# A change to a kernel

A Trainium2 kernel in Tile. Each change is traced through the code before it is run; then its result is given, and at the end why.

## The inputs

The reference program's inputs, by name, type and shape:

~~~text
L0_attn_a_x: float32 [2, 2048, 512]
L0_attn_a_W_rvk: float32 [1536, 512]
L0_attn_a_W_out: float32 [512, 512]
L0_attn_a_time_decay: float32 [512]
L0_attn_a_time_first: float32 [512]
L0_attn_b_in_proj_w: float32 [2048, 512]
L0_attn_b_conv_w: float32 [1024, 1, 4]
L0_attn_b_conv_b: float32 [1024]
L0_attn_b_x_proj_w: float32 [160, 1024]
L0_attn_b_dt_proj_w: float32 [1024, 128]
L0_attn_b_dt_proj_b: float32 [1024]
L0_attn_b_A_log: float32 [1024, 16]
L0_attn_b_D_param: float32 [1024]
L0_attn_b_out_proj_w: float32 [512, 1024]
L0_ffn_lut: float32 [16]
L0_ffn_gate_idx: int32 [1376, 512]
L0_ffn_up_idx: int32 [1376, 512]
L0_ffn_down_idx: int32 [512, 1376]
~~~

## The kernel

This version passes the check below.

~~~python
from contextlib import ExitStack
import concourse.bass as bass
import concourse.tile as tile
from concourse import mybir
from concourse.masks import make_identity
from concourse._compat import with_exitstack
F32 = mybir.dt.float32
I32 = mybir.dt.int32
AF = mybir.ActivationFunctionType
ALU = mybir.AluOpType
PSUM = bass.MemoryType.PSUM
DRAM = bass.MemoryType.DRAM
P = 128
NTOK = 4096
SEQ = 2048
C = 512
KC = C // P
FF = 1376
NF = (FF + P - 1) // P
NLUT = 16
DI = 1024
ND = DI // P
NS = 16
RK = 128
KCONV = 4
EPS = 1e-5
TA = 512
TB = 256
SLOTS = 32
NQ = NS // 4
TINY = 1e27
HUGE = 1e30
def rows(i):
    return min(P, FF - i * P)
class Line:
    def __init__(self):
        self.items = []
    def at(self, t, fn, *args):
        self.items.append((t, len(self.items), fn, args))
    def emit(self):
        for _, _, fn, args in sorted(self.items, key=lambda item: item[:2]):
            fn(*args)
@with_exitstack
def block_kernel(ctx: ExitStack, tc: tile.TileContext, a: dict, out: bass.AP):
    nc = tc.nc
    V, S, G, PE = nc.vector, nc.scalar, nc.gpsimd, nc.tensor
    const = ctx.enter_context(tc.tile_pool(name="const", bufs=1))
    dram = ctx.enter_context(tc.tile_pool(name="dram", bufs=1, space=DRAM))
    ident = const.tile([P, P], F32, name="ident")
    make_identity(nc, ident)
    mhalf = const.tile([P, 4], F32, name="mhalf")
    G.memset(mhalf, -0.5)
    lut = const.tile([P, NLUT], F32, name="lut")
    nc.sync.dma_start(lut, a["lut"].partition_broadcast(P))
    wff = [dram.tile([P, 3 * C], F32, name=f"wff{i}") for i in range(NF)]
    x1d = [dram.tile([TA, C], F32, name=f"x1d{i}") for i in range(NTOK // TA)]
    def layernorm_T(xt, n, xnT, small, new_xn, trp):
        st = small.tile([P, n, 6], F32, tag="st", name="st")
        mv = small.tile([P, n, 2], F32, tag="mv", name="mv")
        rs = small.tile([P, n, 1], F32, tag="rs", name="rs")
        for j in range(n):
            V.bn_stats(st[:, j, :], xt(j))
            V.bn_aggr(mv[:, j, :], st[:, j, :])
        G.tensor_scalar(rs, mv[:, :, 1:2], EPS, None, ALU.add)
        G.tensor_tensor(rs[:, :, 0], rs[:, :, 0], mhalf[:, :n], ALU.pow)
        for j in range(n):
            xn = new_xn()
            V.tensor_scalar(xn, xt(j), mv[:, j, 0:1], rs[:, j, :], ALU.subtract, ALU.mult)
            tr = trp.tile([P, KC, P], F32, tag="mm", name="tr")
            for k in range(KC):
                PE.transpose(tr[:, k, :], xn[:, k * P : (k + 1) * P], ident)
            S.copy(xnT[:, :, j * P : (j + 1) * P], tr)
    with ExitStack() as pa:
        wpool = pa.enter_context(tc.tile_pool(name="a_w", bufs=1))
        xp = pa.enter_context(tc.tile_pool(name="a_x", bufs=2))
        xnp = pa.enter_context(tc.tile_pool(name="a_xn", bufs=2))
        small = pa.enter_context(tc.tile_pool(name="a_small", bufs=2))
        carp = pa.enter_context(tc.tile_pool(name="a_car", bufs=2))
        wk = pa.enter_context(tc.tile_pool(name="a_wk", bufs=11))
        lp = pa.enter_context(tc.tile_pool(name="a_lut", bufs=1))
        mmp = pa.enter_context(tc.tile_pool(name="a_mm", bufs=5, space=PSUM))
        lkp = pa.enter_context(tc.tile_pool(name="a_lk", bufs=3, space=PSUM))
        wcol = wpool.tile([P, KC], F32, name="wcol")
        ucol = wpool.tile([P, KC], F32, name="ucol")
        nc.sync.dma_start(wcol, a["time_decay"])
        nc.sync.dma_start(ucol, a["time_first"])
        S.activation(wcol, wcol, AF.Exp)
        V.tensor_scalar(wcol, wcol, -1.0, None, ALU.mult)
        wu = wpool.tile([P, KC], F32, name="wu")
        nwu = wpool.tile([P, KC], F32, name="nwu")
        V.tensor_tensor(wu, wcol, ucol, ALU.add)
        V.tensor_scalar(nwu, wu, -1.0, None, ALU.mult)
        wrvk = wpool.tile([P, KC, 3 * C], F32, name="wrvk")
        wout = wpool.tile([P, KC, C], F32, name="wout")
        def load_x(i):
            xt = xp.tile([P, TA // P, C], F32, tag="x", name="x")
            nc.sync.dma_start(
                xt, a["x"][i * TA : (i + 1) * TA, :].rearrange("(j p) c -> p j c", p=P)
            )
            return xt
        first = load_x(0)
        for k in range(KC):
            nc.sync.dma_start(wrvk[:, k, :], a["w_rvk"][k * P : (k + 1) * P, :])
        nc.sync.dma_start(wout, a["w_out"].rearrange("(k p) d -> p k d", p=P))
        poly = wpool.tile([P, NLUT], I32, name="poly")
        V.tensor_copy(poly, lut.bitcast(I32))
        for k in range(4):
            half = poly.rearrange("p (a t b) -> p a t b", t=2, b=1 << k)
            V.tensor_tensor(half[:, :, 1, :], half[:, :, 1, :], half[:, :, 0, :], ALU.bitwise_xor)
        def lookup(i):
            def it(name, bufs=1):
                return lp.tile([P, 3 * C], I32, tag=name, name=name, bufs=bufs)
            ix = it("ix", 2)
            nc.sync.dma_start(ix, a["idx"][i])
            m = [it(f"m{k}") for k in range(4)]
            for k in range(4):
                V.tensor_scalar(m[k], ix, 31 - k, 31, ALU.logical_shift_left,
                                ALU.arith_shift_right)
            m01 = it("m01")
            V.tensor_tensor(m01, m[0], m[1], ALU.bitwise_and)
            def low(to, hi):
                c = [poly[:, 4 * hi + i : 4 * hi + i + 1] for i in range(4)]
                V.tensor_scalar(to, m[0], c[1], c[0], ALU.bitwise_and, ALU.bitwise_xor)
                V.scalar_tensor_tensor(to, m[1], c[2], to, ALU.bitwise_and, ALU.bitwise_xor)
                V.scalar_tensor_tensor(to, m01, c[3], to, ALU.bitwise_and, ALU.bitwise_xor)
            g, t = it("g"), it("t", 2)
            low(t, 3)
            V.tensor_tensor(t, t, m[2], ALU.bitwise_and)
            low(g, 2)
            V.tensor_tensor(t, t, g, ALU.bitwise_xor)
            V.tensor_tensor(t, t, m[3], ALU.bitwise_and)
            low(g, 1)
            V.tensor_tensor(g, g, m[2], ALU.bitwise_and)
            V.tensor_tensor(t, t, g, ALU.bitwise_xor)
            low(g, 0)
            V.tensor_tensor(t, t, g, ALU.bitwise_xor)
            nc.sync.dma_start(wff[i], t.bitcast(F32))
        BF16 = mybir.dt.bfloat16
        rest = wpool.tile([P, NLUT], F32, name="rest")
        wide = wpool.tile([P, NLUT], F32, name="wide")
        V.tensor_copy(rest, lut)
        pieces = wpool.tile([P, 3, NLUT, P], BF16, name="pieces")
        for q in range(3):
            piece = wpool.tile([P, NLUT], BF16, name=f"piece{q}")
            V.tensor_copy(piece, rest)
            V.tensor_copy(wide, piece)
            V.tensor_tensor(rest, rest, wide, ALU.subtract)
            for j in range(NLUT):
                S.activation(pieces[:, q, j, :], ident, AF.Copy, scale=wide[:, j : j + 1])
        def lookup_pe(i):
            ix = lp.tile([P, 3 * C], I32, tag="ix", name="ix", bufs=2)
            nc.sync.dma_start(ix, a["idx"][i])
            ixb = lp.tile([P, 3 * C], BF16, tag="ixb", name="ixb", bufs=1)
            S.copy(ixb, ix)
            w = [lkp.tile([P, C], F32, tag="lk", name="lk") for _ in range(3)]
            for j in range(NLUT):
                one = lp.tile([P, 3 * C], BF16, tag="one", name="one", bufs=3)
                V.tensor_scalar(one, ixb, float(j), None, ALU.is_equal)
                for q in range(3):
                    for b in range(3):
                        PE.matmul(w[b], lhsT=pieces[:, q, j, :], rhs=one[:, b * C : (b + 1) * C],
                                  start=(j == 0 and q == 0), stop=(j == NLUT - 1 and q == 2))
            t = lp.tile([P, 3 * C], I32, tag="t", name="t", bufs=2)
            for b in range(3):
                S.copy(t.bitcast(F32)[:, b * C : (b + 1) * C], w[b])
            nc.sync.dma_start(wff[i], t.bitcast(F32))
        nchunk = NTOK // TA
        car = None
        for ci in range(nchunk):
            xt = first if ci == 0 else load_x(ci)
            xnT = xp.tile([P, KC, TA], F32, tag="xnT", name="xnT")
            layernorm_T(lambda j: xt[:, j, :], TA // P, xnT, small,
                        lambda: xnp.tile([P, C], F32, tag="xn", name="xn"), mmp)
            yT = xp.tile([P, KC, TA], F32, tag="yT", name="yT", bufs=1)
            for c in range(KC):
                def proj(which):
                    ps = mmp.tile([P, TA], F32, tag="mm", name="ps")
                    lo = which * C + c * P
                    for k in range(KC):
                        PE.matmul(ps, lhsT=wrvk[:, k, lo : lo + P], rhs=xnT[:, k, :],
                                  start=(k == 0), stop=(k == KC - 1))
                    return ps
                def t(name):
                    return wk.tile([P, TA], F32, tag="wk", name=name)
                k_ps, r_ps, v_ps = proj(2), proj(0), proj(1)
                w1 = wcol[:, c : c + 1]
                er = t("er")
                S.activation(er, r_ps, AF.Exp, scale=-1.0)
                st3 = wk.tile([P, 3, TA + 1], F32, tag="opq", name="opq", bufs=2)
                o, pp, qq = (st3[:, d, :] for d in range(3))
                if ci % (SEQ // TA) == 0:
                    V.memset(o[:, 0:1], -1e38)
                    V.memset(pp[:, 0:1], 0.0)
                    V.memset(qq[:, 0:1], 0.0)
                else:
                    S.copy(st3[:, :, 0], car[:, :, c])
                if c == 0:
                    nxt = carp.tile([P, 3, KC], F32, tag="car", name="car")
                old, new = slice(0, TA), slice(1, TA + 1)
                V.tensor_tensor_scan(o[:, new], w1.to_broadcast([P, TA]), k_ps, o[:, 0:1],
                                     ALU.add, ALU.max)
                e = t("e")
                V.scalar_tensor_tensor(e, o[:, old], w1, k_ps, ALU.add, ALU.subtract)
                a2, aa = (mmp.tile([P, TA], F32, tag="mm", name=n) for n in ("a2", "aa"))
                b2, bb, aaS = t("b2"), t("bb"), t("aaS")
                S.activation(b2, e, AF.Relu)
                S.activation(b2, b2, AF.Exp, scale=-1.0)
                S.activation(a2, e, AF.Relu, scale=-1.0)
                S.activation(a2, a2, AF.Exp, scale=-1.0)
                S.activation(bb, e, AF.Relu, bias=nwu[:, c : c + 1])
                S.activation(bb, bb, AF.Exp, scale=-1.0)
                S.activation(aaS, e, AF.Relu, bias=wu[:, c : c + 1], scale=-1.0)
                S.activation(aaS, aaS, AF.Exp, scale=-1.0)
                S.copy(aa, aaS)
                bv, vb = t("bv"), t("vb")
                V.tensor_tensor(bv, b2, v_ps, ALU.mult)
                V.tensor_tensor(vb, bb, v_ps, ALU.mult)
                V.tensor_tensor_scan(pp[:, new], a2, bv, pp[:, 0:1], ALU.mult, ALU.add)
                V.tensor_tensor_scan(qq[:, new], a2, b2, qq[:, 0:1], ALU.mult, ALU.add)
                S.copy(nxt[:, :, c], st3[:, :, TA])
                G.tensor_tensor(aaS, aaS, pp[:, old], ALU.mult)
                G.tensor_tensor(vb, aaS, vb, ALU.add)
                V.tensor_tensor(aa, aa, qq[:, old], ALU.mult)
                V.tensor_tensor(aa, aa, bb, ALU.add)
                V.scalar_tensor_tensor(aa, er, 1.0, aa, ALU.add, ALU.mult)
                V.reciprocal(aa, aa)
                V.tensor_tensor(yT[:, c, :], vb, aa, ALU.mult)
            car = nxt
            for j in range(TA // P):
                po = mmp.tile([P, C], F32, tag="mm", name="po")
                for k in range(KC):
                    PE.matmul(po, lhsT=yT[:, k, j * P : (j + 1) * P], rhs=wout[:, k, :],
                              start=(k == 0), stop=(k == KC - 1))
                V.tensor_tensor(xt[:, j, :], xt[:, j, :], po, ALU.add)
            nc.sync.dma_start(x1d[ci].rearrange("(j p) c -> p j c", p=P), xt)
            for i in range(NF * ci // nchunk, NF * (ci + 1) // nchunk):
                (lookup_pe if i % 2 else lookup)(i)
    with ExitStack() as pb:
        NWS, LEAD = 18, 8.0
        wpool = pb.enter_context(tc.tile_pool(name="b_w", bufs=1))
        xp = pb.enter_context(tc.tile_pool(name="b_x", bufs=8))
        wsp = pb.enter_context(tc.tile_pool(name="b_ws", bufs=NWS))
        tp = pb.enter_context(tc.tile_pool(name="b_T", bufs=4))
        hp = pb.enter_context(tc.tile_pool(name="b_h", bufs=7))
        up = pb.enter_context(tc.tile_pool(name="b_u", bufs=2))
        dp = pb.enter_context(tc.tile_pool(name="b_d", bufs=2))
        dbp = pb.enter_context(tc.tile_pool(name="b_db", bufs=6))
        accp = pb.enter_context(tc.tile_pool(name="b_acc", bufs=10))
        bcp = pb.enter_context(tc.tile_pool(name="b_bc", bufs=2))
        sgp = pb.enter_context(tc.tile_pool(name="b_sg", bufs=3))
        wk = pb.enter_context(tc.tile_pool(name="b_wk", bufs=2))
        small = pb.enter_context(tc.tile_pool(name="b_small", bufs=2))
        bcd_p = pb.enter_context(tc.tile_pool(name="b_bcd", bufs=2, space=DRAM))
        mmp = pb.enter_context(tc.tile_pool(name="b_mm", bufs=5, space=PSUM))
        dap = pb.enter_context(tc.tile_pool(name="b_dA", bufs=3, space=PSUM))
        cw = wpool.tile([P, ND, KCONV], F32, name="cw")
        cb = wpool.tile([P, ND], F32, name="cb")
        dtb = wpool.tile([P, ND], F32, name="dtb")
        dcol = wpool.tile([P, ND], F32, name="dcol")
        acol = wpool.tile([P, ND, NS], F32, name="acol")
        for tl, nm in ((cw, "conv_w"), (cb, "conv_b"), (dtb, "dt_b"), (dcol, "D"), (acol, "A_log")):
            nc.sync.dma_start(tl, a[nm])
        S.activation(acol, acol, AF.Exp)
        V.tensor_scalar(acol, acol, -1.0, -1.0 / TINY, ALU.mult, ALU.min)
        hst = wpool.tile([P, ND, NS], F32, name="hst")
        h0 = wpool.tile([P, ND, NS], F32, name="h0")
        G.memset(hst, 0.0)
        cst = wpool.tile([P, ND, KCONV - 1], F32, name="cst")
        wxp = wpool.tile([P, ND, RK + 2 * NS], F32, name="wxp")
        wdt = wpool.tile([P, DI], F32, name="wdt")
        nc.sync.dma_start(wxp, a["x_proj"].rearrange("(k p) d -> p k d", p=P))
        nc.sync.dma_start(wdt, a["dt_proj"])
        nchunk = NTOK // TB
        NJ = TB // P
        AT = dict(total=0.33, y=0.8, decay=1.21, grow=2.09, fold=1.06, gates=(2.16, 2.45, 25.66,
                  27.84), front=(5.83, 5.99, 7.39, 7.89), f2=(8.76, 8.77, 12.81, 14.35, 15.01,
                  16.17), f1=(21.25, 21.73, 22.74, 24.29, 28.1, 26.05), f2d=16.73, f1d=29.27,
                  x=10.88, step0=20.93, step1=9.71, step=2.01, exp=0.09, log=1.5, fix=1.99, du=2.95,
                  carry=3.37, zero=4.03, proj=1.94, frontln=2.97, f2ln=5.36, f1ln=18.5, store=23.2,
                  taps=1.25, conv=0.16, unit=1.77, add=0.71, silu=-0.26, hT=0.34, scale=0.37,
                  turn=1.08, gsilu=0.28)
        line = Line()
        xs = {}
        def mm(name="ps"):
            return mmp.tile([P, 2, TB], F32, tag="mm", name=name)
        class Stream:
            def __init__(self):
                self.wanted = []
            def piece(self, first, last, src):
                box = {}
                self.wanted.append((first, len(self.wanted), last, src, box))
                return box
            def lay(self):
                self.wanted.sort(key=lambda p: p[:2])
                free = []
                for n, (first, _, last, src, box) in enumerate(self.wanted):
                    t = first - LEAD
                    if n >= NWS:
                        t = max(t, max(free[: n - NWS + 1]) + 0.001)
                    assert t < first, (n, t, first)
                    free.append(last)
                    line.at(t, self.load, src, box)
            def load(self, src, box):
                box["w"] = wsp.tile([P, C], F32, tag="w", name="w")
                nc.sync.dma_start(box["w"], src)
        stream = Stream()
        def load_x(ci):
            xs[ci] = []
            for j in range(NJ):
                x1 = xp.tile([P, C], F32, tag="x", name="x")
                r = (ci * TB + j * P) % TA
                nc.sync.dma_start(x1, x1d[(ci * TB + j * P) // TA][r : r + P, :])
                xs[ci].append(x1)
        def store_x(ci):
            for j in range(NJ):
                r = ci * TB + j * P
                nc.sync.dma_start(out[r : r + P, :], xs[ci][j])
            del xs[ci]
        def ln(t, ci, box):
            def stats():
                box["xnT"] = tp.tile([P, KC, TB], F32, tag="xnT", name="xnT")
                st = small.tile([P, NJ, 6], F32, tag="st", name="st")
                mv = small.tile([P, NJ, 2], F32, tag="mv", name="mv")
                rs = small.tile([P, NJ, 1], F32, tag="rs", name="rs")
                for j in range(NJ):
                    V.bn_stats(st[:, j, :], xs[ci][j])
                    V.bn_aggr(mv[:, j, :], st[:, j, :])
                G.tensor_scalar(rs, mv[:, :, 1:2], EPS, None, ALU.add)
                G.tensor_tensor(rs[:, :, 0], rs[:, :, 0], mhalf[:, :NJ], ALU.pow)
                nrs = small.tile([P, NJ, 1], F32, tag="nrs", name="nrs")
                G.tensor_scalar(nrs, rs, -1.0, None, ALU.mult)
                box["mv"], box["rs"], box["nrs"] = mv, rs, nrs
            def scale(j):
                box["xn", j] = wk.tile([P, C], F32, tag="xn", name="xn")
                nm = small.tile([P, 1], F32, tag=f"nm{j}", name="nm")
                S.activation(nm, box["mv"][:, j, 0:1], AF.Copy, scale=box["nrs"][:, j, :])
                S.activation(box["xn", j], xs[ci][j], AF.Identity, bias=nm, scale=box["rs"][:, j, :])
            def turn(j):
                tr = mmp.tile([P, KC, P], F32, tag="mm", name="tr")
                for k in range(KC):
                    PE.transpose(tr[:, k, :], box["xn", j][:, k * P : (k + 1) * P], ident)
                S.copy(box["xnT"][:, :, j * P : (j + 1) * P], tr)
            line.at(t, stats)
            for j in range(NJ):
                line.at(t + AT["scale"] + 0.1 * j, scale, j)
                line.at(t + AT["turn"] + 0.1 * j, turn, j)
        def residual(t, dt, ci, n, lhsT, src):
            po = []
            w = [stream.piece(t + dt * i, t + dt * i + 0.01, src(i)) for i in range(n)]
            def first():
                for j in range(NJ):
                    po.append(mmp.tile([P, C], F32, tag="mm", name="po"))
            def one(i):
                lw = lhsT(i)
                m = lw.shape[0]
                for j in range(NJ):
                    PE.matmul(po[j], lhsT=lw[:, j * P : (j + 1) * P], rhs=w[i]["w"][:m],
                              start=(i == 0), stop=(i == n - 1))
            def add(j):
                V.tensor_tensor(xs[ci][j], xs[ci][j], po[j], ALU.add)
            line.at(t, first)
            for i in range(n):
                line.at(t + dt * i + 0.005, one, i)
            for j in range(NJ):
                line.at(t + dt * n + AT["add"] + 0.15 * j, add, j)
        def feed_forward(t_ln, times, td, dtd, ci):
            box, hT, ps = {}, {}, {}
            ln(t_ln, ci, box)
            def product(w, m, to):
                w = w["w"].rearrange("p (k f) -> p k f", k=KC)
                for k in range(KC):
                    PE.matmul(to[:m], lhsT=w[:, k, :m], rhs=box["xnT"][:, k, :],
                              start=(k == 0), stop=(k == KC - 1))
            def half(i, j, w):
                if i + 1 < NF:
                    ps[i, j] = mm("pgu"[j : j + 2])
                    for n in range(2):
                        product(w[n], P, ps[i, j][:, n, :])
                else:
                    if j == 0:
                        ps[i, 0] = ps[i, 1] = mm()
                    product(w[0], rows(i), ps[i, j][:, j, :])
            def gate(i):
                h = hp.tile([P, 2, TB], F32, tag="hT", name="hT")
                hT[i], hT[i + 1] = h[: rows(i), 0, :], h[:, 1, :]
                if i + 1 < NF:
                    S.activation(h, ps[i, 0], AF.Silu)
                else:
                    m = rows(i)
                    S.activation(h[:m, 0, :], ps[i, 0][:m, 0, :], AF.Silu)
                ps[i, "h"] = h
            def close(i):
                h = ps[i, "h"]
                if i + 1 < NF:
                    V.tensor_tensor(h, h, ps[i, 1], ALU.mult)
                else:
                    m = rows(i)
                    V.tensor_tensor(h[:m, 0, :], h[:m, 0, :], ps[i, 0][:m, 1, :], ALU.mult)
            for i, ti in zip(range(0, NF, 2), times):
                d = 0.65 if i + 1 < NF else 0.3
                for j in range(2):
                    tj = ti + d * j
                    w = [stream.piece(tj, tj + 0.01, wff[i + n][:, j * C : (j + 1) * C])
                         for n in range(min(2, NF - i))]
                    line.at(tj + 0.005, half, i, j, w)
                line.at(ti + d + AT["silu"], gate, i)
                line.at(ti + 2 * d + AT["hT"], close, i)
            residual(td, dtd, ci, NF, lambda i: hT[i], lambda i: wff[i][:, 2 * C :])
        def front(t_ln, times, tx, ci, box):
            ln(t_ln, ci, box)
            xin, ps = {}, {}
            def product(cp, w):
                ps[cp] = mm()
                for j in range(2):
                    wj = w[j]["w"].rearrange("p (k f) -> p k f", k=KC)
                    for k in range(KC):
                        PE.matmul(ps[cp][:, j, :], lhsT=wj[:, k, :], rhs=box["xnT"][:, k, :],
                                  start=(k == 0), stop=(k == KC - 1))
            def copy(cp):
                two = slice(2 * cp, 2 * cp + 2)
                x = xin[cp] = wk.tile([P, 2, TB + KCONV - 1], F32, tag="xin", name="xin")
                if ci % (SEQ // TB) == 0:
                    G.memset(x[:, :, : KCONV - 1], 0.0)
                else:
                    S.copy(x[:, :, : KCONV - 1], cst[:, two, :])
                S.copy(x[:, :, KCONV - 1 :], ps[cp])
                S.copy(cst[:, two, :], x[:, :, TB:])
                for j in range(2):
                    c = 2 * cp + j
                    S.activation(ps[cp][:, j, :], ps[cp][:, j, :], AF.Identity,
                                 bias=cb[:, c : c + 1], scale=cw[:, c, KCONV - 1 : KCONV])
            def taps(cp, j):
                c = 2 * cp + j
                for i in range(KCONV - 1):
                    V.scalar_tensor_tensor(ps[cp][:, j, :], xin[cp][:, j, i : i + TB],
                                           cw[:, c, i : i + 1], ps[cp][:, j, :], ALU.mult, ALU.add)
            def unit(cp):
                if cp == 0:
                    box["u"] = up.tile([P, ND, TB], F32, tag="u", name="u")
                S.activation(box["u"][:, 2 * cp : 2 * cp + 2, :], ps[cp], AF.Silu)
            for cp, tp_ in enumerate(times):
                w = [stream.piece(tp_, tp_ + 0.01, a["in_proj"][2 * cp + j]) for j in range(2)]
                line.at(tp_ + 0.005, product, cp, w)
                line.at(tp_ + AT["conv"], copy, cp)
                for j in range(2):
                    line.at(tp_ + AT["taps"] + 0.35 * j, taps, cp, j)
                line.at(tp_ + AT["unit"], unit, cp)
            def x_product():
                p2 = mm()
                for j, (lo, m) in enumerate(((0, RK), (RK, 2 * NS))):
                    for c in range(ND):
                        PE.matmul(p2[:m, j, :], lhsT=wxp[:, c, lo : lo + m], rhs=box["u"][:, c, :],
                                  start=(c == 0), stop=(c == ND - 1))
                bcs = wk.tile([2 * NS, TB], F32, tag="bcs", name="bcs", bufs=1)
                S.copy(bcs, p2[: 2 * NS, 1, :])
                box["dtl"] = wk.tile([P, TB], F32, tag="dtl", name="dtl")
                S.copy(box["dtl"], p2[:, 0, :])
                box["bcd"] = bcd_p.tile([2 * NS, TB], F32, tag="bcd", name="bcd")
                nc.sync.dma_start(box["bcd"], bcs)
            line.at(tx, x_product)
        def step_size(t, box, half):
            ps, w1, lt = {}, {}, {}
            def product(q):
                if q == 0:
                    box["dl", half] = dp.tile([P, 4, TB], F32, tag="dl", name="dl")
                    box["du", half] = dp.tile([P, 4, TB], F32, tag="du", name="du")
                dl = box["dl", half]
                ps[q] = mm()
                for j in range(2):
                    c = 4 * half + 2 * q + j
                    PE.matmul(ps[q][:, j, :], lhsT=wdt[:, c * P : (c + 1) * P], rhs=box["dtl"],
                              start=True, stop=True)
                for j in range(2):
                    c = 4 * half + 2 * q + j
                    S.activation(dl[:, 2 * q + j, :], ps[q][:, j, :], AF.Relu, bias=dtb[:, c : c + 1])
                    S.activation(ps[q][:, j, :], ps[q][:, j, :], AF.Abs, bias=dtb[:, c : c + 1])
            def grow(q):
                S.activation(ps[q], ps[q], AF.Exp, scale=-1.0)
                w1[q] = wk.tile([P, 2, TB], F32, tag="w1", name="w1")
                S.activation(w1[q], ps[q], AF.Identity, bias=1.0)
            def log(q):
                lt[q] = wk.tile([P, 2, TB], F32, tag="lt", name="lt")
                S.activation(lt[q], w1[q], AF.Ln)
            def correct(q):
                V.scalar_tensor_tensor(ps[q], w1[q], 1.0, ps[q], ALU.subtract, ALU.subtract)
                V.tensor_tensor(lt[q], lt[q], ps[q], ALU.subtract)
            def close(q):
                two = slice(2 * q, 2 * q + 2)
                dl, du = box["dl", half], box["du", half]
                G.tensor_tensor(dl[:, two, :], dl[:, two, :], lt[q], ALU.add)
                G.tensor_tensor(du[:, two, :], dl[:, two, :],
                                box["u"][:, 4 * half + 2 * q : 4 * half + 2 * q + 2, :], ALU.mult)
            def carry(q):
                for j in range(2):
                    c = 4 * half + 2 * q + j
                    S.activation(h0[:, c, :], acol[:, c, :], AF.Exp,
                                 scale=box["dl", half][:, 2 * q + j, 0:1])
            def cut(q):
                c = 4 * half + 2 * q
                G.tensor_tensor(h0[:, c : c + 2, :], h0[:, c : c + 2, :], hst[:, c : c + 2, :], ALU.mult)
                G.memset(box["dl", half][:, 2 * q : 2 * q + 2, 0:1], HUGE)
            for q in range(2):
                tq = t + AT["step"] * q
                line.at(tq, product, q)
                line.at(tq + AT["exp"], grow, q)
                line.at(tq + AT["log"], log, q)
                line.at(tq + AT["fix"], correct, q)
                line.at(tq + AT["du"], close, q)
                line.at(tq + AT["carry"], carry, q)
                line.at(tq + AT["zero"], cut, q)
        def scan(t, gates, ci, box):
            y, sg, bs, cs, db, wi, acc = {}, {}, {}, {}, {}, {}, {}
            def load(half, q):
                for w, to in ((0, bs), (1, cs)):
                    b = to[half, q] = bcp.tile([P, 4, TB], F32, tag=f"bc{w}", name=f"bc{w}")
                    r = w * NS + 4 * q
                    nc.sync.dma_start(b, box["bcd"][r : r + 4, :].partition_broadcast(P))
            def gate(cp, w):
                ps = mm()
                for j in range(2):
                    wj = w[j]["w"].rearrange("p (k f) -> p k f", k=KC)
                    for k in range(KC):
                        PE.matmul(ps[:, j, :], lhsT=wj[:, k, :], rhs=box["xnT"][:, k, :],
                                  start=(k == 0), stop=(k == KC - 1))
                wi[cp] = ps
            def unit(cp):
                sg[cp] = sgp.tile([P, 2, TB], F32, tag="sg", name="sg")
                S.activation(sg[cp], wi[cp], AF.Silu)
            def grow(half, q, c4):
                d = db[half, q, c4] = dbp.tile([P, 4, TB], F32, tag="db", name="db")
                G.tensor_tensor(d, box["du", half][:, c4, :].unsqueeze(1).to_broadcast([P, 4, TB]),
                                bs[half, q], ALU.mult)
                if ci % (SEQ // TB):
                    G.tensor_tensor(d[:, :, 0], d[:, :, 0],
                                    h0[:, 4 * half + c4, 4 * q : 4 * q + 4], ALU.add)
            def decay(half, q, c4, m):
                h = db[half, q, c4, m] = dap.tile([P, 2, TB], F32, tag="dA", name="h")
                for n in range(2):
                    col = 4 * q + 2 * m + n
                    S.activation(h[:, n, :], box["dl", half][:, c4, :], AF.Exp,
                                 scale=acol[:, 4 * half + c4, col : col + 1])
            def run(half, q, c4, m):
                h, d = db[half, q, c4, m], db[half, q, c4]
                two = slice(2 * m, 2 * m + 2)
                def flat(x):
                    return x.rearrange("p n t -> p (n t)")
                V.tensor_tensor_scan(flat(h), flat(h), flat(d[:, two, :]), 0.0, ALU.mult, ALU.add)
                V.tensor_tensor(d[:, two, :], h, cs[half, q][:, two, :], ALU.mult)
                c, col = 4 * half + c4, 4 * q + 2 * m
                V.tensor_copy(hst[:, c, col : col + 2], h[:, :, TB - 1])
            def fold(half, q, c4):
                d, k = db[half, q, c4], (half, q // 2, c4)
                G.tensor_tensor(d[:, 0:2, :], d[:, 0:2, :], d[:, 2:4, :], ALU.add)
                if q % 2 == 0:
                    acc[k] = accp.tile([P, TB], F32, tag="acc", name="acc")
                else:
                    G.tensor_tensor(d[:, 0, :], d[:, 0, :], acc[k], ALU.add)
                G.tensor_tensor(acc[k], d[:, 0, :], d[:, 1, :], ALU.add)
            def total(half, cp):
                y[cp] = mm("y")
                for j in range(2):
                    for n in range(2):
                        PE.matmul(y[cp][:, j, :], lhsT=ident, rhs=acc[half, n, 2 * cp + j - 4 * half],
                                  start=(n == 0), stop=(n == 1))
            def close(cp):
                for j in range(2):
                    c = 2 * cp + j
                    V.scalar_tensor_tensor(y[cp][:, j, :], box["u"][:, c, :], dcol[:, c : c + 1],
                                           y[cp][:, j, :], ALU.mult, ALU.add)
                V.tensor_tensor(box["u"][:, 2 * cp : 2 * cp + 2, :], sg[cp], y[cp], ALU.mult)
            for half in range(2):
                th = t + half * SLOTS / 2
                for cp in (2 * half, 2 * half + 1):
                    tg = gates[cp]
                    w = [stream.piece(tg, tg + 0.01, a["in_proj"][ND + 2 * cp + j]) for j in range(2)]
                    line.at(tg + 0.005, gate, cp, w)
                    line.at(tg + AT["gsilu"], unit, cp)
                    line.at(th + SLOTS / 2 + AT["total"] + 2.0 * (cp % 2), total, half, cp)
                    line.at(th + SLOTS / 2 + AT["y"] + 2.0 * (cp % 2), close, cp)
                for q in range(NQ):
                    line.at(th + 4 * q - 4.0, load, half, q)
                    for c4 in range(4):
                        s, k = th + 4 * q + c4, (half, q, c4)
                        line.at(s - AT["grow"], grow, *k)
                        for m in range(2):
                            line.at(s - AT["decay"] + 0.5 * m, decay, *k, m)
                            line.at(s + 0.5 * m, run, *k, m)
                        line.at(s + AT["fold"], fold, *k)
        def project(t, dt, ci, box):
            residual(t, dt, ci, ND, lambda c: box["u"][:, c, :],
                     lambda c: a["out_proj"][c * P : (c + 1) * P, :])
        boxes = {}
        for w in range(-2, nchunk + 1):
            t = SLOTS * w
            if 0 <= w < nchunk:
                scan(t, [t + g - 3.0 * (w == 0 and g < 5) for g in AT["gates"]], w, boxes[w])
                step_size(t + (AT["step1"] if w > 0 else -6.0), boxes[w], 1)
            if w > 0:
                project(t + AT["proj"], 0.32, w - 1, boxes[w - 1])
                feed_forward(t + AT["f2ln"], [t + f for f in AT["f2"]], t + AT["f2d"], 0.33, w - 1)
                line.at(t + AT["store"], store_x, w - 1)
            if w == 0:
                line.at(t - 1.0, load_x, 1)
                feed_forward(t - 0.5, [t + 1.2 + 1.31 * i for i in range(6)], t + 8.4, 0.33, 1)
            if -1 <= w < nchunk - 1:
                boxes[w + 1] = {}
                late = 8.7 if w == 0 else 0.0
                front(t + AT["frontln"] + 1.15 * late, [t + f + late for f in AT["front"]], t + AT["x"] + late, w + 1,
                      boxes[w + 1])
                step_size(t + AT["step0"], boxes[w + 1], 0)
            if w != -1 and w + 2 < nchunk:
                line.at(t + 18.0, load_x, w + 2)
                feed_forward(t + AT["f1ln"], [t + f for f in AT["f1"]], t + AT["f1d"], 0.33, w + 2)
        stream.lay()
        with tc.manual_schedule():
            line.emit()
def kernel(**inputs):
    import numpy as np
    import concourse.bacc as bacc
    from concourse.bass_utils import run_bass_kernel_spmd
    def get(name):
        return np.asarray(inputs[name])
    def slices(v, n):
        v = np.pad(v, ((0, 0), (0, n * P - v.shape[1])))
        v = v.reshape(v.shape[0] // P, P, n, P).transpose(2, 1, 0, 3)
        return v.reshape(n, P, -1)
    def cols(v):
        v = v.reshape(v.shape[0] // P, P, *v.shape[1:])
        return np.swapaxes(v, 0, 1)
    x = get("L0_attn_a_x")
    arrays = {
        "x": x.reshape(NTOK, C),
        "w_rvk": get("L0_attn_a_W_rvk").T,
        "w_out": get("L0_attn_a_W_out").T,
        "time_decay": cols(get("L0_attn_a_time_decay")),
        "time_first": cols(get("L0_attn_a_time_first")),
        "in_proj": slices(get("L0_attn_b_in_proj_w").T, 2 * ND),
        "conv_w": cols(get("L0_attn_b_conv_w").reshape(DI, KCONV)),
        "conv_b": cols(get("L0_attn_b_conv_b")),
        "x_proj": get("L0_attn_b_x_proj_w").T,
        "dt_proj": get("L0_attn_b_dt_proj_w").T,
        "dt_b": cols(get("L0_attn_b_dt_proj_b")),
        "A_log": cols(get("L0_attn_b_A_log")),
        "D": cols(get("L0_attn_b_D_param")),
        "out_proj": get("L0_attn_b_out_proj_w").T,
        "lut": get("L0_ffn_lut").reshape(1, NLUT),
        "idx": np.concatenate(
            [slices(get("L0_ffn_gate_idx").T, NF), slices(get("L0_ffn_up_idx").T, NF),
             np.pad(get("L0_ffn_down_idx").T, ((0, NF * P - FF), (0, 0))).reshape(NF, P, C)],
            axis=2,
        ),
    }
    nc = bacc.Bacc("TRN2", target_bir_lowering=False, num_devices=1)
    given, args = {}, {}
    for name, v in arrays.items():
        v = np.ascontiguousarray(v)
        given[f"in_{name}"] = v
        args[name] = nc.dram_tensor(
            f"in_{name}", v.shape, mybir.dt.from_np(v.dtype), kind="ExternalInput"
        ).ap()
    out = nc.dram_tensor("out_x", (NTOK, C), F32, kind="ExternalOutput").ap()
    with tile.TileContext(nc) as tc:
        block_kernel(tc, args, out)
    r = run_bass_kernel_spmd(nc, [given], core_ids=[0])
    return r.results[0]["out_x"].reshape(x.shape)
~~~

## The check

Each version is built for the chip and then run in the instruction-level simulator with its race detector on. The run must end, and the outputs must be finite and agree with the reference within bounds. A version can fail by a data race, a semaphore race, a deadlock, NaN or inf, wrong values, a read of memory that it has not written, or a refusal by the build. The simulator fills memory that was never written with NaN and refuses most reads of bytes that still belong to an earlier tile. Tile gives a tile its slot at its first write; tiles of one tag take their slots in the order in which the code first writes them, while other ready work may be reordered; a deadlock over slots is found when the kernel is built.

## Change 1, to the kernel above

~~~diff
--- before.py
+++ after.py
@@ -118,6 +118,7 @@
                                 ALU.arith_shift_right)
             m01 = it("m01")
             V.tensor_tensor(m01, m[0], m[1], ALU.bitwise_and)
+            yield
             def low(to, hi):
                 c = [poly[:, 4 * hi + i : 4 * hi + i + 1] for i in range(4)]
                 V.tensor_scalar(to, m[0], c[1], c[0], ALU.bitwise_and, ALU.bitwise_xor)
@@ -125,13 +126,16 @@
                 V.scalar_tensor_tensor(to, m01, c[3], to, ALU.bitwise_and, ALU.bitwise_xor)
             g, t = it("g"), it("t", 2)
             low(t, 3)
+            yield
             V.tensor_tensor(t, t, m[2], ALU.bitwise_and)
             low(g, 2)
             V.tensor_tensor(t, t, g, ALU.bitwise_xor)
+            yield
             V.tensor_tensor(t, t, m[3], ALU.bitwise_and)
             low(g, 1)
             V.tensor_tensor(g, g, m[2], ALU.bitwise_and)
             V.tensor_tensor(t, t, g, ALU.bitwise_xor)
+            yield
             low(g, 0)
             V.tensor_tensor(t, t, g, ALU.bitwise_xor)
             nc.sync.dma_start(wff[i], t.bitcast(F32))
@@ -160,10 +164,58 @@
                     for b in range(3):
                         PE.matmul(w[b], lhsT=pieces[:, q, j, :], rhs=one[:, b * C : (b + 1) * C],
                                   start=(j == 0 and q == 0), stop=(j == NLUT - 1 and q == 2))
+                yield
             t = lp.tile([P, 3 * C], I32, tag="t", name="t", bufs=2)
             for b in range(3):
                 S.copy(t.bitcast(F32)[:, b * C : (b + 1) * C], w[b])
             nc.sync.dma_start(wff[i], t.bitcast(F32))
+        def feed_forward():
+            nj = TB // P
+            x1 = x1d[0][:TB, :].rearrange("(j p) c -> p j c", p=P)
+            xt = lp.tile([P, nj, C], F32, tag="fx", name="fx")
+            nc.sync.dma_start(xt, x1)
+            xnT = lp.tile([P, KC, TB], F32, tag="fT", name="fT")
+            layernorm_T(lambda j: xt[:, j, :], nj, xnT, small,
+                        lambda: xnp.tile([P, C], F32, tag="xn", name="xn"), mmp)
+            yield
+            po = [lkp.tile([P, C], F32, tag="lk", name="po") for _ in range(nj)]
+            last = None
+            def down():
+                i, h, w = last
+                for j in range(nj):
+                    PE.matmul(po[j], lhsT=h[: rows(i), j * P : (j + 1) * P],
+                              rhs=w[: rows(i), 2 * C :], start=(i == 0), stop=(i == NF - 1))
+            for i in range(NF):
+                w = lp.tile([P, 3 * C], I32, tag="ix", name="w", bufs=2).bitcast(F32)
+                nc.sync.dma_start(w, wff[i])
+                gu = lkp.tile([P, 2, TB], F32, tag="lk", name="gu")
+                for d in range(2):
+                    wd = w[:, d * C : (d + 1) * C].rearrange("p (k f) -> p k f", k=KC)
+                    for k in range(KC):
+                        PE.matmul(gu[: rows(i), d, :], lhsT=wd[:, k, : rows(i)], rhs=xnT[:, k, :],
+                                  start=(k == 0), stop=(k == KC - 1))
+                if last:
+                    down()
+                yield
+                h = lp.tile([P, TB], F32, tag="fh", name="fh", bufs=2)
+                S.activation(h[: rows(i)], gu[: rows(i), 0, :], AF.Silu)
+                V.tensor_tensor(h[: rows(i)], h[: rows(i)], gu[: rows(i), 1, :], ALU.mult)
+                last = i, h, w
+            down()
+            for j in range(nj):
+                V.tensor_tensor(xt[:, j, :], xt[:, j, :], po[j], ALU.add)
+            nc.sync.dma_start(x1, xt)
+        lots = [(lookup, range(0, NF, 2), 5, 0, 27), (lookup_pe, range(1, NF, 2), 16, 0, 28)]
+        lots = [((s for i in part for s in how(i)), n * len(part), lo, hi) for how, part, n, lo, hi in lots]
+        lots.append((feed_forward(), NF + 1, 28, 31))
+        def put(block):
+            for steps, n, lo, hi in lots:
+                if lo <= block < hi:
+                    for _ in range(n * (block - lo) // (hi - lo), n * (block + 1 - lo) // (hi - lo)):
+                        next(steps, None)
+                if block == hi - 1:
+                    for _ in steps:
+                        pass
         nchunk = NTOK // TA
         car = None
         for ci in range(nchunk):
@@ -225,6 +277,7 @@
                 V.scalar_tensor_tensor(aa, er, 1.0, aa, ALU.add, ALU.mult)
                 V.reciprocal(aa, aa)
                 V.tensor_tensor(yT[:, c, :], vb, aa, ALU.mult)
+                put(KC * ci + c)
             car = nxt
             for j in range(TA // P):
                 po = mmp.tile([P, C], F32, tag="mm", name="po")
@@ -233,8 +286,6 @@
                               start=(k == 0), stop=(k == KC - 1))
                 V.tensor_tensor(xt[:, j, :], xt[:, j, :], po, ALU.add)
             nc.sync.dma_start(x1d[ci].rearrange("(j p) c -> p j c", p=P), xt)
-            for i in range(NF * ci // nchunk, NF * (ci + 1) // nchunk):
-                (lookup_pe if i % 2 else lookup)(i)
     with ExitStack() as pb:
         NWS, LEAD = 18, 8.0
         wpool = pb.enter_context(tc.tile_pool(name="b_w", bufs=1))
@@ -278,7 +329,7 @@
                   x=10.88, step0=20.93, step1=9.71, step=2.01, exp=0.09, log=1.5, fix=1.99, du=2.95,
                   carry=3.37, zero=4.03, proj=1.94, frontln=2.97, f2ln=5.36, f1ln=18.5, store=23.2,
                   taps=1.25, conv=0.16, unit=1.77, add=0.71, silu=-0.26, hT=0.34, scale=0.37,
-                  turn=1.08, gsilu=0.28)
+                  turn=1.08, g1ln=-0.5, g1=1.2, g1s=1.31, late=8.7, step1a=-6.0, gsilu=0.28)
         line = Line()
         xs = {}
         def mm(name="ps"):
@@ -344,9 +395,9 @@
             for j in range(NJ):
                 line.at(t + AT["scale"] + 0.1 * j, scale, j)
                 line.at(t + AT["turn"] + 0.1 * j, turn, j)
-        def residual(t, dt, ci, n, lhsT, src):
-            po = []
-            w = [stream.piece(t + dt * i, t + dt * i + 0.01, src(i)) for i in range(n)]
+        def residual(times, ci, lhsT, src):
+            po, n = [], len(times)
+            w = [stream.piece(t, t + 0.01, src(i)) for i, t in enumerate(times)]
             def first():
                 for j in range(NJ):
                     po.append(mmp.tile([P, C], F32, tag="mm", name="po"))
@@ -358,11 +409,11 @@
                               start=(i == 0), stop=(i == n - 1))
             def add(j):
                 V.tensor_tensor(xs[ci][j], xs[ci][j], po[j], ALU.add)
-            line.at(t, first)
-            for i in range(n):
-                line.at(t + dt * i + 0.005, one, i)
+            line.at(times[0], first)
+            for i, t in enumerate(times):
+                line.at(t + 0.005, one, i)
             for j in range(NJ):
-                line.at(t + dt * n + AT["add"] + 0.15 * j, add, j)
+                line.at(times[-1] + 0.33 + AT["add"] + 0.15 * j, add, j)
         def feed_forward(t_ln, times, td, dtd, ci):
             box, hT, ps = {}, {}, {}
             ln(t_ln, ci, box)
@@ -405,7 +456,7 @@
                     line.at(tj + 0.005, half, i, j, w)
                 line.at(ti + d + AT["silu"], gate, i)
                 line.at(ti + 2 * d + AT["hT"], close, i)
-            residual(td, dtd, ci, NF, lambda i: hT[i], lambda i: wff[i][:, 2 * C :])
+            residual([td + dtd * i for i in range(NF)], ci, lambda i: hT[i], lambda i: wff[i][:, 2 * C :])
         def front(t_ln, times, tx, ci, box):
             ln(t_ln, ci, box)
             xin, ps = {}, {}
@@ -549,6 +600,8 @@
                 c, col = 4 * half + c4, 4 * q + 2 * m
                 V.tensor_copy(hst[:, c, col : col + 2], h[:, :, TB - 1])
             def fold(half, q, c4):
+                if ci == nchunk - 1:
+                    return
                 d, k = db[half, q, c4], (half, q // 2, c4)
                 G.tensor_tensor(d[:, 0:2, :], d[:, 0:2, :], d[:, 2:4, :], ALU.add)
                 if q % 2 == 0:
@@ -556,7 +609,17 @@
                 else:
                     G.tensor_tensor(d[:, 0, :], d[:, 0, :], acc[k], ALU.add)
                 G.tensor_tensor(acc[k], d[:, 0, :], d[:, 1, :], ALU.add)
+            def spread(half, q, c4):
+                c = 4 * half + c4
+                if q == 0 and c % 2 == 0:
+                    y[c // 2] = mm("y")
+                for n in range(4):
+                    PE.matmul(y[c // 2][:, c % 2, :], lhsT=ident, rhs=db[half, q, c4][:, n, :],
+                              start=(q == 0 and n == 0 and c % 2 == 0),
+                              stop=(q == NQ - 1 and n == 3 and c % 2 == 1), skip_group_check=True)
             def total(half, cp):
+                if ci == nchunk - 1:
+                    return
                 y[cp] = mm("y")
                 for j in range(2):
                     for n in range(2):
@@ -586,29 +649,36 @@
                             line.at(s - AT["decay"] + 0.5 * m, decay, *k, m)
                             line.at(s + 0.5 * m, run, *k, m)
                         line.at(s + AT["fold"], fold, *k)
-        def project(t, dt, ci, box):
-            residual(t, dt, ci, ND, lambda c: box["u"][:, c, :],
+                        if ci == nchunk - 1:
+                            line.at(s + 1.6, spread, *k)
+        def project(times, ci, box):
+            residual(times, ci, lambda c: box["u"][:, c, :],
                      lambda c: a["out_proj"][c * P : (c + 1) * P, :])
         boxes = {}
-        for w in range(-2, nchunk + 1):
+        for w in range(-1, nchunk + 1):
             t = SLOTS * w
             if 0 <= w < nchunk:
                 scan(t, [t + g - 3.0 * (w == 0 and g < 5) for g in AT["gates"]], w, boxes[w])
-                step_size(t + (AT["step1"] if w > 0 else -6.0), boxes[w], 1)
+                step_size(t + (AT["step1"] if w > 0 else AT["step1a"]), boxes[w], 1)
             if w > 0:
-                project(t + AT["proj"], 0.32, w - 1, boxes[w - 1])
+                early = 12.0 if w == nchunk else 0.0
+                project([t + AT["proj"] + 0.32 * i - early * (i < ND // 2) for i in range(ND)], w - 1,
+                        boxes[w - 1])
                 feed_forward(t + AT["f2ln"], [t + f for f in AT["f2"]], t + AT["f2d"], 0.33, w - 1)
                 line.at(t + AT["store"], store_x, w - 1)
             if w == 0:
-                line.at(t - 1.0, load_x, 1)
-                feed_forward(t - 0.5, [t + 1.2 + 1.31 * i for i in range(6)], t + 8.4, 0.33, 1)
+                line.at(t + AT["g1ln"] - 1.0, load_x, 1)
+                feed_forward(t + AT["g1ln"], [t + AT["g1"] + AT["g1s"] * i for i in range(6)],
+                             t + AT["g1"] + 5.5 * AT["g1s"], 0.33, 1)
             if -1 <= w < nchunk - 1:
                 boxes[w + 1] = {}
-                late = 8.7 if w == 0 else 0.0
+                late = AT["late"] if w == 0 else 0.0
                 front(t + AT["frontln"] + 1.15 * late, [t + f + late for f in AT["front"]], t + AT["x"] + late, w + 1,
                       boxes[w + 1])
                 step_size(t + AT["step0"], boxes[w + 1], 0)
-            if w != -1 and w + 2 < nchunk:
+            if w == -1:
+                line.at(t + AT["frontln"] - 3.0, load_x, 0)
+            if w >= 0 and w + 2 < nchunk:
                 line.at(t + 18.0, load_x, w + 2)
                 feed_forward(t + AT["f1ln"], [t + f for f in AT["f1"]], t + AT["f1d"], 0.33, w + 2)
         stream.lay()
~~~

### Trace

1. Hunks in order.
 - `lookup` gains four `yield`s; tags `ix`, `m0`..`m3`, `m01`, `g`, `t` of `lp`.
 - `lookup_pe` gains a `yield` per `j`; tags `ix`, `ixb` (bufs=1), `one` (bufs=3), `t`, and three PSUM tiles of tag `lk` (bufs=3).
 - New `feed_forward()` in phase A on rows 0..255 of `x1d[0]`; tags `fx`, `fT`, `fh`, `ix`, `lk`, `mm`.
 - New `lots` and `put`; `put(KC * ci + c)` in the channel loop; the old loop calling the lookups is removed.
 - `AT` gains `g1ln`, `g1`, `g1s`, `late`, `step1a`.
 - `residual` and `project` take a list of times.
 - Last chunk: `fold` and `total` return early; `spread` accumulates `db` into `y` on PE.
 - The main loop starts at w = -1; chunk 0 is only loaded; half of the last projection moves 12.0 earlier.

2. `lookup`, `lookup_pe` and `feed_forward` contain `yield`, so calling one runs nothing. Does something drive them? `put` calls `next(steps, None)` and drains with `for _ in steps` at `block == hi - 1`. Blocks run 0 to 31, so drains come at 26, 27 and 30, and each generator reaches its end in code order. `feed_forward` starts at block 28, after both drains, so every `wff[i]` it reads has its writing DMA earlier in the code.

3. Which function does each entry of `lots` drive? The line is `[((s for i in part for s in how(i)), n * len(part), lo, hi) for how, part, n, lo, hi in lots]`. In a Python generator expression only the outermost iterable, `part`, is evaluated at creation. `how` is a free variable taken from the comprehension's single cell and is read when the generator runs. By then the comprehension has ended, with `how` bound by its last tuple, `(lookup_pe, range(1, NF, 2), 16, 0, 28)`. The counts `n * len(part)` are outside the inner generator and are right: 30 and 80.
 So generator A (i = 0, 2, 4, 6, 8, 10) calls `lookup_pe`, as does generator B (i = 1, 3, 5, 7, 9). `lookup` is never entered. The values alone would survive this, since `lookup_pe(i)` fills the same `wff[i]`. The question moves to the slots, sized for a single `lookup_pe` at a time.

4. First blocks by hand.
 - Block 0: A gets 30*1//27 = 1 step. It loads `ix`, writes `ixb`(A) with `S.copy(ixb, ix)`, makes `w`(A), writes `one`(A,0) and issues nine matmuls that first-write the three `lk` tiles. All three `lk` slots and the only `ixb` slot are held.
 - Block 0: B gets 80*1//28 = 2 steps. It loads its `ix` (second slot), then `S.copy(ixb, ix)` is the first write of `ixb`(B), then `one`(B,0) and `one`(B,1).
 - Block 1: A gets 30*2//27 - 1 = 1 step, `one`(A,1). B gets 80*2//28 - 2 = 3 steps, `one`(B,2..4).
 - Block 2: A gets 30*3//27 - 2 = 1 step, `one`(A,2).

5. Can `ixb`(B) get its slot? `ixb` has `bufs=1`. `ixb`(A) is read by `V.tensor_scalar(one, ixb, float(j), None, ALU.is_equal)` for every j from 0 to 15, so it is released only after `one`(A,15) is written. `ixb`(B) therefore waits for `one`(A,15).
 Can A reach j = 15? Tiles of tag `one` are first written in code order: A0, B0, B1, A1, B2, and so on. `one`(A,1) comes after `one`(B,0), whose writer reads `ixb`(B). The cycle is: `ixb`(B) waits for `one`(A,15); that comes after `one`(B,0) in its tag; `one`(B,0) waits for `ixb`(B). It closes in block 0 and 1.

6. Could reordering of ready work escape it? Letting other instructions pass does not help, because `one`(A,1) may not take its slot ahead of `one`(B,0).
 Suppose `ixb` had been free; would the rest run? B's matmuls first-write three more `lk` tiles, with none released until A's three `S.copy(..., w[b])` after j = 15. `one`(B,0), `one`(B,1) and `one`(B,2) would then sit unread in all three `one` slots, `one`(B,3) would wait, and `one`(A,2) stands behind it. A second, independent cycle arises. The drain loops at blocks 26 and 27 only append code after these writes and break neither.

7. Had A been `lookup`, would the sharing hold? `lookup` takes `ix` and releases it before its first `yield`; `m*`, `g` and `m01` belong to it alone; `t` has two slots for one tile of each kind; `lk`, `ixb` and `one` would belong to B alone. The intended design is consistent, so the binding alone breaks it.

8. Phase-A `feed_forward`: first writes in tag `lk` go gu0, gu1, po0, po1, gu2. With three slots, po1 waits for gu0, whose readers (`Silu` and the multiply into `h`) are emitted before gu1. gu2 waits for gu1, read before it. `w` keeps two `ix` slots: `down()` for i-1 precedes the load of i+1. `fh` likewise has two. `gu` is [P, 2, 256] F32, one 2 KiB bank, and its two groups run one after the other, so the second `start` clears only bits of a finished group, consistent with the accumulation-flag rule in the Trainium skill's PSUM page. The last tile uses `rows(10)` = 96. Twelve steps over blocks 28, 29, 30 match twelve yields; the tail stores `x1` before phase B's `load_x(0)`.

9. `spread`: `start` is set only for q = 0, n = 0, even c. The odd column half then finds clear bits and overwrites first, then adds; this is the first-matmul-only idiom for groups on disjoint columns of one bank in that PSUM page. `db` holds four products after both `run`s (s and s + 0.5), and `spread` sits at s + 1.6. `fold` no longer alters `d` for that chunk, and `acc` is read nowhere else then.

10. `residual`: the old call gave t + dt*i, the new list the same. The add time uses `times[-1] + 0.33`, equal to the old end for dt = 0.33 and 0.01 later for 0.32. The early half of the last projection begins at t - 10.06 and reads `u` columns 0..3, closed at t - 15.2 and t - 13.2. Two `po` and two `y` tiles leave one `mm` slot for the gates. Whether `stream.lay`'s assertion holds with the moved pieces is not summed; it would run in phase B's code.

11. Weighing. The late-bound `how` makes both generators run `lookup_pe`, and interleaving two of them through `ixb` (one slot), `one` and `lk` gives a slot cycle that every schedule meets. It lies in the first blocks of phase A, before any output, and no other fault was established. The forecast is that the build finds a deadlock over slots.

Verdict before the run: it deadlocks (chance of passing: 6 in 100).

### Result

The version deadlocked.

~~~text
DeadlockException: Deadlock detected!
Tile ixb_324 (needed by I-325, InstTensorCopy from kernel.py::158) is waiting for a slot of tag 'ixb' (without tag= or offset=, a tile's tag is its name) of pool 'a_lut' (bufs=1); all of that tag's slots are held by ixb_306.
Tile ix_1536 (needed by I-1537, InstDMACopy from kernel.py::156) is waiting for a slot of tag 'ix' (without tag= or offset=, a tile's tag is its name) of pool 'a_lut' (bufs=2); all of that tag's slots are held by ix_322, ix_896.
If the tiles on a line above must be live at the same time, raise bufs= for their tag or give some of them another tag.
  line 732, in kernel: with tile.TileContext(nc) as tc:
~~~

## Trying a fix

Steps 3 to 5 found the fault. `ixb_324`, needed at line 158 by the copy in `lookup_pe`, waits for the one slot of `ixb`, held by `ixb_306`. The repair must fix `how` when each generator is made. Separately, `times[-1] + 0.33` moves a projection's second add to 5.37, after `ln` at 5.36.

~~~diff
--- before.py
+++ after.py
@@ -207,5 +207,5 @@
             nc.sync.dma_start(x1, xt)
         lots = [(lookup, range(0, NF, 2), 5, 0, 27), (lookup_pe, range(1, NF, 2), 16, 0, 28)]
-        lots = [((s for i in part for s in how(i)), n * len(part), lo, hi) for how, part, n, lo, hi in lots]
+        lots = [((s for g in map(how, part) for s in g), n * len(part), lo, hi) for how, part, n, lo, hi in lots]
         lots.append((feed_forward(), NF + 1, 28, 31))
         def put(block):
@@ -414,5 +414,5 @@
                 line.at(t + 0.005, one, i)
             for j in range(NJ):
-                line.at(times[-1] + 0.33 + AT["add"] + 0.15 * j, add, j)
+                line.at(times[-1] + 0.3 + AT["add"] + 0.15 * j, add, j)
         def feed_forward(t_ln, times, td, dtd, ci):
             box, hT, ps = {}, {}, {}
~~~

`map(how, part)` is the outermost iterable, so it binds each function at creation: `lookup` takes the even tiles, and only one `lookup_pe` at a time holds `ixb` and `lk`. The second edit puts a projection's adds at 5.19 and 5.34, before the statistics at 5.36. In the last chunk the `mm` count reaches five of five, near 9.7, 16.73 and 25.66 among other times, without exceeding it. The risk left is an unrun phase B, chiefly `spread` and its unclosed column groups. Chance of passing: 82 in 100.

The patched version passed the check.

The run confirms that binding `how` at creation ends the deadlock and that the rest of the change passes with both edits; nothing was run on a chip. It is a cure and keeps both interleaved lookups. A helper function with its own `how` would also serve. The second edit is not proven: no run tested `times[-1] + 0.33` alone. It brings feed-forward adds 0.03 earlier too; a later `f2ln` is another place.

## Why change 1 failed

In a Python generator expression only the outermost iterable is evaluated at creation; every other free name is read when the generator runs. That is Python's rule for the printed code. In the kernel before the change, each lookup call ran to its end before the next began, so its tiles never had to share slots with a half-finished call.

One rule more, read from the code and proven by no run: `Line.emit` sorts by time and breaks a tie by registration. The old add at 5.36 stood, rounding aside, level with `ln` and ahead of it by registration, because `project` is called before `feed_forward`. A later add lets `V.bn_stats` read rows without the projection.

On a chip. The build stops while the instructions are being ordered, so no program exists and nothing reaches a chip.

The trace in hindsight. The forecast was right. Step 3 decided it, by reading `how` as late bound, and step 5 named the very tag of the message, `ixb`. Step 6's second cycle through `lk` and `one` has the same cause, is not named by the message, and is gone in the patched version. Step 10 left the assertion in `stream.lay` unsummed; the failing run settles that it held, because the exception is raised at the line `with tile.TileContext(nc) as tc:`, when the context is left, after `block_kernel` and its call to `stream.lay` had run to their end. Step 10 also found the add 0.01 later, but did not compare it with `f2ln`; whether that alone would fail the check stays open.

To carry over. When a change turns calls into generators built inside a comprehension, check which names the inner expression reads only when it is run. Then count slots for the function that really runs, interleaved with itself. Where order comes from sorted times, compare even a shift of 0.01 with the next reader's time.
